# A change to a kernel

A Trainium2 kernel in raw Bass. Each change is traced through the code before it is run; then its result is given, and at the end why.

## The inputs

From the reference program:

~~~python
kernel_name = 'mk_gnn_resnorm_d4_gnn_r8_8b0f88'
~~~

The reference program's inputs, by name, type and shape:

~~~text
x: float32 [12500, 32]
src: int32 [212500]
dst: int32 [212500]
edge_attr_3: float32 [212500, 3]
L0_gnn_W1: float32 [32, 64]
L0_gnn_b1: float32 [64]
L0_gnn_W2: float32 [64, 64]
L0_gnn_b2: float32 [64]
L0_gnn_W3: float32 [64, 64]
L0_gnn_b3: float32 [64]
L0_gnn_W4: float32 [64, 32]
L0_gnn_b4: float32 [32]
L2_gnn_W1: float32 [64, 32, 32]
L2_gnn_R1: float32 [32, 32]
L2_gnn_b1: float32 [32]
L2_gnn_g1: float32 [32]
L2_gnn_be1: float32 [32]
L2_gnn_W2: float32 [64, 32, 32]
L2_gnn_R2: float32 [32, 32]
L2_gnn_b2: float32 [32]
L2_gnn_g2: float32 [32]
L2_gnn_be2: float32 [32]
L2_gnn_W3: float32 [64, 32, 32]
L2_gnn_R3: float32 [32, 32]
L2_gnn_b3: float32 [32]
L2_gnn_g3: float32 [32]
L2_gnn_be3: float32 [32]
L3_gnn_w: float32 [4, 32, 32]
L3_gnn_fc_w: float32 [1, 64]
L3_gnn_fc_b: float32 [1]
L3_gnn_bias: float32 [32]
~~~

## The kernel

This version passes the check below. Parts that the changes do not touch are left out, as marked.

~~~python
from contextlib import ExitStack
import concourse.bass as bass
from concourse import mybir
F32 = mybir.dt.float32
BF16 = mybir.dt.bfloat16
F16 = mybir.dt.float16
F8 = mybir.dt.float8e4
I32 = mybir.dt.int32
ALU = mybir.AluOpType
ACT = mybir.ActivationFunctionType
AX = mybir.AxisListType
DVE = mybir.EngineType.DVE
# ... lines 13 to 16 left out
NT = -(-N // P)
# ... lines 18 to 28 left out
RING = 4
# ... lines 30 to 36 left out
BLOCKS = NT // BT
RCH = ET // P
LINEAR = ["gin1", "gin2", "gcn1", "gcn2"]
LW = 12
KN = 5
KSTEP = 2
PAIR = 40
PN = PAIR * KN
PAIRS = 50
KT = PAIRS * PAIR
KCOLS = KT // P + 1
KC = NT * KN
NCH = 9
HIS = 11
ROWB = NCH * HIS * PN
CHB = HIS * PN
NEAR_HALVES = {"gin1": 24, "gin2": 36, "gcn1": 22, "gcn2": 22}
DENSE = {p: ET - G * n for p, n in NEAR_HALVES.items()}
DENSE_NODES = {"gin1": 9800, "gin2": 8400, "gcn1": PAIRS * PN, "gcn2": PAIRS * PN}
UNIT = 2
UN = UNIT * PN
UNITS = {"gin1": DENSE_NODES["gin1"] // PN, "gin2": DENSE_NODES["gin2"] // UN, "gcn1": DENSE_NODES["gcn1"] // UN,
         "gcn2": DENSE_NODES["gcn2"] // UN}
CUT = 48
SEEN = max(DENSE.values()) + CUT
PIECES = 6
CODE_RING = 8
STEPS = PAIR // KSTEP
# ... lines 65 to 70 stand in the diff
BASIS = KS + K12
STARTS = (0, 352, 704, 1056, 1408)
SIZES = (384, 384, 384, 384, 256)
MOST = max(SIZES)
SEAM = 8
HEADS = 4
SCAL = 2 * HEADS
# ... lines 78 to 90 left out
def chunk_halves(q):
    return STARTS[q] // G, SIZES[q] // G, sum(SIZES[:q]) // G
def near_halves(p):
    return NEAR_HALVES.get(p, HALVES)
class Signal:
    WAY = ["close"]
    def __init__(self, sem, plan, lead=0, wide=None):
        self.sem, self.lead = sem, lead
        self.plans = {"close": plan, "wide": plan if wide is None else wide}
        self.bases = {}
        for way, events in self.plans.items():
            n, self.bases[way] = 0, {}
            for phase in events:
                self.bases[way][phase] = n
                n += events[phase]
    @property
    def plan(self):
        return self.plans[self.WAY[0]]
    def events(self, phase):
        return self.plan[phase]
    def done(self, phase, k):
        return k + (self.bases[self.WAY[0]][phase] + self.lead + 1)
def build(nc, x, src_tile, dst_tile, dst_base, half_base, src_row, dst_ext, attr_tile, gW1, gb1, gW2, gb2, gW3, gb3,
          gW4, gb4, sW, sR, sb_, sg, sbe, aw, fc_w, fc_b, abias, out):
    ctx = ExitStack()
    with ctx:
        def sb(name, shape, dt=F32):
            return ctx.enter_context(nc.sbuf_tensor(name, shape, dt))
        def sem(name):
            return ctx.enter_context(nc.semaphore(name))
# ... lines 121 to 125 left out
        counts_d = nc.dram_tensor("counts_d", [PAIRS, NCH, P, CHB // 2], BF16).ap()
# ... lines 127 to 132 left out
        SPLINE = ["sp1", "sp2", "sp3"]
# ... lines 134 to 156 left out
        staged_counts = nodes[:, 0:ROWB // 2].bitcast(F8).rearrange("p (s n) -> p s n", s=2)
        staged_out = nodes[:, 0:ROWB // 2].bitcast(BF16).rearrange("p (s n) -> p s n", s=2)
        staged_pad = nodes[:, 0:ROWB // 2].rearrange("p (s n) -> p s n", s=2)[:, :, NT * PN // 4:]
        code_i = nodes[:, 0:KC].bitcast(I32)
        near_src = nodes[:, KC:KC + ET + DIST].bitcast(I32)
        pairs_at = KC + ET + DIST
# ... lines 163 to 315 left out
        ps = ctx.enter_context(nc.psum_tensor("ps", [P, 8, 512], F32))
# ... lines 317 to 321 left out
        AGGREGATES = [p for p in PASSES if p != "collect"]
# ... lines 323 to 325 left out
        chunked = sum(SIZES) // G
        onehot_ready = Signal(sem("onehot_ready"), {**{p: near_halves(p) + 1 for p in LINEAR}, "apply": chunked},
                              wide={p: halves + (p in LINEAR) for p in AGGREGATES})
        sums_ready = Signal(sem("sums_ready"), {**near_subs, "apply": chunked * SUBS}, lead=RING * SUBS, wide=every)
        added = Signal(sem("added"), {p: SUB * near_subs[p] for p in LINEAR}, lead=2 * SUB,
                       wide={p: ET for p in AGGREGATES})
        u_ready = Signal(sem("u_ready"), {**made_u, "apply": chunked * SUBS}, lead=RING * SUBS, wide=made_u)
        ut_ps = Signal(sem("ut_ps"), {}, lead=2, wide={p: subs for p in SPLINE})
        ut_ready = Signal(sem("ut_ready"), {}, lead=2, wide={p: subs for p in SPLINE})
        z_ready = Signal(sem("z_ready"), {}, lead=4, wide={p: 2 * subs for p in SPLINE})
        y_ready = Signal(sem("y_ready"), {}, lead=4 * SUBS, wide={p: 2 * subs for p in SPLINE})
        msg_ready = Signal(sem("msg_ready"), {}, wide={p: 2 * subs for p in SPLINE})
        v_ready = Signal(sem("v_ready"), {p: ET for p in SPLINE}, lead=2 * G, wide={})
        mom_ps = Signal(sem("mom_ps"), {p: ET for p in SPLINE}, lead=8, wide={})
        mom_added = Signal(sem("mom_added"), {p: ET for p in SPLINE}, lead=8, wide={})
        mom_zero = Signal(sem("mom_zero"), {p: halves + 2 for p in SPLINE}, wide={})
        agg_ps = Signal(sem("agg_ps"), {p: halves + 1 for p in SPLINE}, lead=2, wide={})
        agg_added = Signal(sem("agg_added"), {**{p: halves + 1 for p in SPLINE}, "apply": chunked}, lead=2, wide={})
# ... lines 344 to 350 stand in the diff
        near_idx_in = sem("near_idx_in")
        firsts_known = sem("firsts_known")
        dst_rows_in = sem("dst_rows_in")
        edges_known = sem("edges_known")
        edges_in = sem("edges_in")
        grid_made = sem("grid_made")
# ... lines 357 to 361 left out
        counts_out = [sem("counts_out0"), sem("counts_out1")]
# ... lines 363 to 365 left out
        basis_made = Signal(sem("basis_made"), {p: halves for p in SPLINE}, wide={})
        hat_step = Signal(sem("hat_step"), {p: 3 * halves for p in SPLINE}, wide={})
# ... lines 368 to 374 left out
        scal_copied = Signal(sem("scal_copied"), {"collect": halves}, lead=RING)
# ... lines 376 to 382 left out
        bas_ready = Signal(sem("bas_ready"), {}, lead=2, wide={"gin1": halves})
# ... lines 384 to 405 left out
        HIDDEN = ["gin1", "gin2"]
        hid_ps = Signal(sem("hid_ps"), {p: BLOCKS for p in HIDDEN})
        hid_ready = Signal(sem("hid_ready"), {p: BLOCKS for p in HIDDEN}, lead=2)
        fm_ps = Signal(sem("fm_ps"), {"gin1": BLOCKS})
        out_ps = Signal(sem("out_ps"), {p: BLOCKS for p in NODE}, lead=2)
        out_done = Signal(sem("out_done"), {p: BLOCKS for p in NODE}, lead=4)
        fm_done = Signal(sem("fm_done"), {"gin1": BLOCKS}, lead=1)
        TURNED = ["x", "gin2", "gcn1", "sp1", "sp2", "sp3", "collect"]
        PROJ = ["sp1", "sp2", "sp3", "collect"]
        tstaged = Signal(sem("tstaged"), {p: BLOCKS for p in TURNED[1:]})
        turned_ps = Signal(sem("turned_ps"), {p: BLOCKS for p in TURNED}, lead=2)
        turned = Signal(sem("turned"), {p: BLOCKS for p in TURNED}, lead=2)
        proj_ps = Signal(sem("proj_ps"), {p: BLOCKS for p in PROJ}, lead=2)
        proj_done = Signal(sem("proj_done"), {p: BLOCKS for p in PROJ}, lead=2)
        to_pe = sem("to_pe")
        from_pe = sem("from_pe")
        to_act = sem("to_act")
        from_act = sem("from_act")
        cstaged = Signal(sem("cstaged"), {}, wide={"rows": SCAL, "tiles": HEADS})
        cturn_ps = Signal(sem("cturn_ps"), {}, lead=2, wide={"rows": SCAL, "tiles": HEADS})
        cturned = Signal(sem("cturned"), {}, lead=1, wide={"rows": SCAL, "tiles": HEADS})
# ... lines 427 to 433 stand in the diff
                eng.sem_inc(s.sem, s.lead)
        def two_ways(eng, rest, counters=()):
            eng.wait_ge(far_known, 1)
            is_far = eng.value_load(far_i[0:1, 0:1], min_val=0, max_val=1)
            before = [c[0] for c in counters]
            with eng.If(is_far == 0):
                Signal.WAY[0] = "close"
                rest(True)
            for c, n in zip(counters, before):
                c[0] = n
            with eng.Else():
                Signal.WAY[0] = "wide"
                rest(False)
            Signal.WAY[0] = "close"
        def ring_uses(p, close, r):
            n = 0
            for q in PASSES[1 if close else 0:PASSES.index(p)]:
                ring = ring_of(q, close)
                n += (near_halves(q) if close else halves) // ring if r < ring else 0
            return n
        def pieces_before(p, r):
            return sum(len(range(r, UNITS[q] * NCH, PIECES)) for q in LINEAR[1:LINEAR.index(p)])
        def moment_place(t):
            at_ = 256 * (t % 2)
            return ps[:, (t // 2) % SUB, at_:at_ + K12 * TW]
        def sums_place(p, s):
            return (6, 64 * (s % 2)) if p == "gin1" else (6 + s % 2, 0)
        def oh_near(p):
            return oh_near1 if p == "gin1" else oh_near2
        def subs_after(p, c):
# ... lines 464 to 469 stand in the diff
        def hold(eng, name, s, value):
            eng.wait_ge(s, value)
            if name == "pool":
                eng.sem_inc(asked_pool, 1)
        def quarter_landed(eng, name, p, r, s, uses):
            hold(eng, name, quarter_in[r][s], uses * (16 * SUB) + 16 * SUB * TURNS * SPLINE.index(p))
        def half_landed(eng, name, p, r, uses):
            if p in SPLINE:
                for s in range(SUBS):
                    quarter_landed(eng, name, p, r, s, uses)
            else:
                hold(eng, name, gathered[p][r], uses * (16 * G))
# ... lines 482 to 512 left out
        def _(sp):
# ... lines 514 to 517 left out
            def store_table(p):
                n = STORES.index(p)
# ... lines 520 to 524 left out
            def index_loads(p, close=True):
                near, ring = close and p in UNITS, ring_of(p, close)
                turns, hpt = (near_halves(p) // RING if near else TURNS), RING
                first = DENSE[p] if near else 0
                with sp.Fori(0, turns) as i:
                    for j in range(hpt):
                        k, r, h = hpt * i + j, j % ring, j % 2
                        tile0 = k * G + first
                        use = (hpt // ring) * i + j // ring
                        if p != "apply":
                            half_landed(sp, "sp", p, r, use)
                            sp.dma_start(idx[:, r, :], src_tile[:, bass.ds(tile0, G)]).then_inc(idx_in[r], 16)
                        if p == "gin1":
                            sp.wait_ge(bas_ready.sem, bas_ready.done(p, k - 2))
                            sp.dma_start(attr[:, h, :, :].rearrange("p t d -> p (t d)"),
                                         attr_tile[:, bass.ds(tile0 * 3, G * 3)]).then_inc(attr_in[h], 16)
                        if p in SPLINE:
                            sp.wait_ge(y_ready.sem, y_ready.done(p, 2 * SUBS * (k - 2) + 2 * SUBS - 1))
                            sp.dma_start(bs[:, h, :, :].rearrange("p t k -> p (t k)"),
                                         basis_d[:, bass.ds(tile0 * BASIS, G * BASIS)]).then_inc(basis_in[h], 16)
                        if p == "apply":
                            sp.wait_ge(u_ready.sem, u_ready.done(p, SUBS * (k - 2) + SUBS - 1))
                            sp.dma_start(rows(p, h).rearrange("p t c -> p (t c)"),
                                         edge_rows[:, bass.ds(tile0 * L3ROW, G * L3ROW)]).then_inc(rows_in[h], 16)
            sp.dma_start(near_idx, src_tile[:, DENSE["gin1"]:ET]).then_inc(near_idx_in, 16)
            def store_pairs():
# ... lines 551 to 557 stand in the diff
                n, e0 = SIZES[q], P * STARTS[q]
                flat_src = src_row.rearrange("p e -> (p e)")
                if q:
                    sp.wait_ge(alpha_made, q)
                for dst, src in ((dst_row, dst_ext[1 + e0:1 + e0 + P * n]), (before_row, dst_ext[e0:e0 + P * n]),
                                 (after_row, dst_ext[2 + e0:2 + e0 + P * n]), (self_row, flat_src[e0:e0 + P * n])):
                    sp.dma_start(dst[:, 0:n].bitcast(I32), src.rearrange("(p e) -> p e", p=P)).then_inc(seg_in, 16)
            def load_rows(q, j):
                first, n, before = chunk_halves(q)
                k, m = first + j, before + j
# ... lines 568 to 582 left out
            def rest(close):
# ... lines 584 to 591 left out
                for p in PASSES[1:-1]:
# ... lines 593 to 596 left out
                    if p == "gcn2" and close:
                        sp.wait_ge(parts_ready, len(UNITS))
                        sp.wait_ge(stored, 16 * PARTS * (STORES.index(p) + 1))
                        sp.dma_start(all_attr, attr_tile).then_inc(all_attr_in, 16)
                    if p == "collect" and close:
                        collect_in_chunks()
                        continue
# ... lines 604 to 615 left out
                if not close:
                    sp.wait_ge(scal_copied.sem, scal_copied.done("collect", halves - 1))
# ... lines 618 to 629 left out
        def _(pool):
# ... lines 631 to 640 left out
            pool.iota(group_i[:, :], pattern=[[KN * P, KCOLS]], base=0, channel_multiplier=KN).then_inc(consts, 1)
            pool.iota(code_i, pattern=[[1, KC]], base=0, channel_multiplier=0).then_inc(consts, 1)
# ... lines 643 to 658 left out
            def gathers(p, close=True):
                near, ring = close and p in UNITS, ring_of(p, close)
                turns, hpt = (near_halves(p) // RING if near else TURNS), RING
                if near and p != "gin1":
                    before = LINEAR[LINEAR.index(p) - 1]
                    for b in range(BLOCKS):
                        cols = slice(b * BN, (b + 1) * BN if b < BLOCKS - 1 else NP + WIN)
                        hold(pool, "pool", out_ps.sem, out_ps.done(before, b))
# ... lines 667 to 675 left out
                def half(k, r, use, held):
                    if p in SPLINE:
                        hold(pool, "pool", u_ready.sem, u_ready.done(p, SUBS * (k - RING) + SUBS - 1))
                    elif p == "collect":
                        hold(pool, "pool", scal_copied.sem, scal_copied.done(p, k - RING))
                        hold(pool, "pool", rows_out[r], 16 * use)
                    else:
                        hold(pool, "pool", sums_ready.sem, sums_ready.done(p, SUBS * (k - ring) + SUBS - 1))
# ... lines 684 to 694 left out
                if close and p == "gin1":
                    hold(pool, "pool", near_idx_in, 16)
                    for k in range(near_halves(p)):
                        half(k, k % ring, k // ring, near_idx)
                    return
                if close and p != "gin2":
                    hold(pool, "pool", all_src_in, 16)
                    for k in range(near_halves(p)):
                        half(k, k % ring, k // ring, all_src[:, DENSE[p] if near else 0:])
                    return
                with pool.Fori(0, turns) as i:
                    for j in range(hpt):
                        half(hpt * i + j, j % ring, (hpt // ring) * i + j // ring, None)
# ... lines 708 to 712 left out
        def _(pe):
# ... lines 714 to 727 left out
            def turns_of_rows(p, k, s):
                g = SUBS * k + s
                hold(pe, "pe", u_ready.sem, u_ready.done(p, g))
                pe.wait_ge(ut_ready.sem, ut_ready.done(p, g - 2))
# ... lines 732 to 734 left out
            def kernels_product(p, k, s, half):
                u = 2 * (SUBS * k + s) + half
                hold(pe, "pe", ut_ready.sem, ut_ready.done(p, SUBS * k + s))
                pe.wait_ge(y_ready.sem, y_ready.done(p, u - 2))
                for q in range(2):
                    last = nc.tensor.matmul(ps[:, 2 + 2 * half + q, :], ut[:, s % 2, 2 * half + q, :],
                                            wk[:, SPLINE.index(p), :, :].rearrange("p k c -> p (k c)"),
# ... lines 742 to 746 left out
            def edge_pass(p):
                with pe.Fori(0, TURNS) as i:
# ... lines 749 to 774 left out
                for q in range(SUB):
                    m = acc_rows(p)
                    last = nc.tensor.matmul(ps[0:m, bank, at_ + q * LW:at_ + (q + 1) * LW], row(q),
                                            oh_near(p)[:, h, s * SUB + q, :], start=True, stop=True)
                last.then_inc(sums_ready.sem, 1)
            def build_counts(n, b, step, ring):
                if b % SUB == 0:
# ... lines 782 to 796 stand in the diff
                        last = nc.tensor.matmul(ps[0:SPLIT1, 7, 256 * h:256 * h + PN], parts1[:, t, 0:SPLIT1],
                                                staged_counts[:, h, t * PN:(t + 1) * PN], start=(t == 0),
                                                stop=(t == NT - 1))
                    if e == STEPS - 1:
                        last.then_inc(pair_used.sem, 1)
                def near(k, y, s, i):
                    if s == 0:
# ... lines 804 to 806 left out
                def turn_(turn, phase, k=None, y=0, i=0):
                    for x in range(2):
                        for e in range(STEPS):
                            f = STEPS * x + e
                            build_counts(TURN_K * turn + KSTEP * f, KSTEP * f, 2 * STEPS * turn + f,
                                         (2 * STEPS * phase + f) % 3)
                            if k is not None and f in NEAR_AT:
                                near(k, y, NEAR_AT.index(f), i)
                            if k is not None or x == 1:
                                dense(2 * turn + (x - 1), 1 - x, e)
# ... lines 817 to 821 left out
            def piece_product(p, c, r, landed, sides, bank):
# ... lines 823 to 825 left out
                for part, m in sides if c < NCH - 1 else sides[::-1]:
                    for t in blocks_:
                        hi = t - c * HIS
                        got = piece(r)[:, :, hi * PN:(hi + 1) * PN]
# ... lines 830 to 833 left out
            def near_pass(p):
                ring = ring_of(p, True)
                sides = [(high_mid, P), (low, HID)] if p == "gin2" else [(parts3g, 3 * C)]
                pe.wait_ge(parts_ready, LINEAR.index(p) + 1)
                for c in range(UNITS[p] * NCH):
                    (u, ch), r = divmod(c, NCH), c % PIECES
# ... lines 840 to 842 left out
                    for k, s in subs_after(p, c):
                        if s == 0:
                            hold(pe, "pe", onehot_ready.sem, onehot_ready.done(p, k))
                            hold(pe, "pe", gathered[p][k % ring], (k // ring + 1) * (16 * G))
                        near_sums(p, k, k % 3, s, lambda q: rows(p, k % ring)[:, s * SUB + q, 0:acc_rows(p)])
            def moments(p):
                l = SPLINE.index(p)
# ... lines 850 to 859 left out
                with pe.Fori(0, HALVES // 2) as i:
# ... lines 861 to 878 left out
            def half_sums(p, q):
                first, n, before = chunk_halves(q)
                with pe.Fori(0, n // 2) as i:
                    for h in range(2):
                        k = 2 * i + (h + before)
# ... lines 884 to 893 left out
            def turn_rows(q):
                first, halves_, _ = chunk_halves(q)
                n, b = SIZES[q], SIZES[q] // P
                hold(pe, "pe", scal_copied.sem, scal_copied.done("collect", first + halves_ - 1))
                for c in range(SCAL):
                    before = SCAL * q + c - 3
# ... lines 900 to 917 left out
            def turn(name):
                proj = {"sp1": rw[:, 0, :], "sp2": rw[:, 1, :], "sp3": rw[:, 2, :], "collect": v8[:, :]}.get(name)
                with pe.Fori(0, BLOCKS // 2) as i:
                    for h in range(2):
                        b = 2 * i + h
                        hold(pe, "pe", tstaged.sem, tstaged.done(name, b))
                        pe.wait_ge(turned.sem, turned.done(name, b - 2))
# ... lines 925 to 934 left out
                    if proj is not None:
                        for h in range(2):
                            b, w = 2 * i + h, proj.shape[-1] // QT
                            hold(pe, "pe", turned.sem, turned.done(name, b))
# ... lines 939 to 943 left out
            def sums_complete(eng, name, p, close):
                if p in added.plan:
                    hold(eng, name, added.sem, added.done(p, added.events(p) - 1))
                if close and p in UNITS:
                    hold(eng, name, unit_added.sem, unit_added.done(p, unit_added.events(p) - 1))
                if p in agg_added.plan:
                    hold(eng, name, agg_added.sem, agg_added.done(p, agg_added.events(p) - 1))
            def node_phase(p, close):
# ... lines 952 to 954 left out
                def hidden_product(b):
                    hold(pe, "pe", hid_ready.sem, hid_ready.done(p, b - (1 if p == "gin1" else 2)))
# ... lines 957 to 964 left out
                for b in range(BLOCKS):
                    if p == "gin1":
                        hold(pe, "pe", hid_ready.sem, hid_ready.done(p, b))
                        hold(pe, "pe", fm_done.sem, fm_done.done(p, b - 1))
# ... lines 969 to 975 left out
                    if p == "gin1":
                        hold(pe, "pe", fm_done.sem, fm_done.done(p, b))
                    if p == "gin2":
                        hold(pe, "pe", hid_ready.sem, hid_ready.done(p, b))
# ... lines 980 to 996 left out
            def chunk_turns(name, n):
                with pe.Fori(0, n // 2) as i:
                    for h in range(2):
                        c = 2 * i + h
                        hold(pe, "pe", cstaged.sem, cstaged.done(name, c))
                        pe.wait_ge(cturned.sem, cturned.done(name, c - 1))
# ... lines 1003 to 1008 left out
            for b in range(BLOCKS):
                pe.wait_ge(turned.sem, turned.done("x", b - 2))
# ... lines 1011 to 1014 left out
            pe.wait_ge(turned.sem, turned.done("x", BLOCKS - 1))
# ... lines 1016 to 1022 left out
            answer(lambda: nc.tensor.transpose(ps[0:1, 7, 0:P], far[:, :], ident[:, :]))
            pe.wait_ge(grid_made, 1)
            for q in range(KCOLS // SUB):
                for part, bank in ((grid_code, q), (grid_lo, 4 + q)):
                    for c in range(SUB):
                        last = nc.tensor.transpose(ps[:, bank, c * P:(c + 1) * P], part[:, q * SUB + c, :], ident[:, :])
                    last.then_inc(grid_turned_ps, 1)
# ... lines 1030 to 1036 stand in the diff
                node_phase("gin1", close)
                answer(lambda: nc.tensor.transpose(ps[:, 7, 0:NT], cnt_rows[:, :], ident[0:NT, 0:NT]))
                for p in LINEAR[1:]:
                    (near_pass if close else edge_pass)(p)
                    node_phase(p, close)
                    if p != "gcn2":
                        turn(p)
                for p in SPLINE:
                    turn(p)
# ... lines 1046 to 1049 left out
                turn("collect")
# ... lines 1051 to 1064 left out
        def _(act):
# ... lines 1066 to 1076 left out
            def turn(name):
                with act.Fori(0, BLOCKS // 2) as i:
                    for h in range(2):
# ... lines 1080 to 1084 left out
                        else:
                            dst, src = acc[0:C, bass.ds(b * BN, BN)], flat(2 * h, BN, C)
                        nc.scalar.activation(dst, src, ACT.Copy).then_inc(turned.sem, 1)
            def hidden(p):
                bias = {"gin1": b1c, "gin2": b3c}[p]
                def relu(b):
# ... lines 1091 to 1093 left out
                    nc.scalar.activation(hid[0:HID, b % 2, :], flat(bank, BN, HID), ACT.Relu,
                                         bias=bias[:, :]).then_inc(hid_ready.sem, 1)
                relu(0)
                for b in range(BLOCKS):
                    if p == "gin1":
# ... lines 1099 to 1101 left out
                        nc.scalar.activation(acc[0:HID, b * BN:(b + 1) * BN], flat(2, BN, HID), ACT.Relu,
                                             bias=b2c[:, :]).then_inc(fm_done.sem, 1)
                    if b + 1 < BLOCKS:
                        relu(b + 1)
            def store_basis():
                with act.Fori(0, HALVES // 2) as i:
                    for h in range(2):
                        k = 2 * i + h
                        act.wait_ge(bas_ready.sem, bas_ready.done("gin1", k))
                        act.dma_start(basis_d[:, bass.ds(k * (G * BASIS), G * BASIS)],
                                      bas[:, h, :, :].rearrange("p t k -> p (t k)")).then_inc(bas_out[h], 16)
            def evict_counts():
                def turn_(turn):
                    for x in range(2):
                        out_ = staged_counts[:, x, 0:NT * PN].rearrange("p (m q w) -> p q m w", q=PAIR, w=KN)
                        for e in range(STEPS):
                            f = STEPS * x + e
                            ring = (2 * STEPS * turn + f) % 3
# ... lines 1120 to 1125 stand in the diff
                                                 ACT.Copy, saturate=False).then_inc(evicted.sem, 1)
                for turn in range(PAIRS // 2):
                    turn_(turn)
            def load_counts(p):
                for c in range(UNITS[p] * NCH):
                    (u, ch), r = divmod(c, NCH), c % PIECES
                    hold(act, "act", piece_used.sem, piece_used.done(p, c - PIECES))
                    act.dma_start(landing(r), counts_d[UNIT * u:UNIT * (u + 1), ch, :, :]
                                  .rearrange("g p n -> p g n")).then_inc(piece_in[r], 16)
            def copy_turned_rows(p):
                with act.Fori(0, HALVES // 2) as i:
                    for h in range(2):
                        for s in range(SUBS):
# ... lines 1139 to 1141 left out
                            nc.scalar.activation(ut[:, s % 2, :, :].rearrange("p t n -> p (t n)"), ps[:, s % 2, :],
                                                 ACT.Copy).then_inc(ut_ready.sem, 1)
            def clear_moments(p):
# ... lines 1145 to 1148 left out
                with act.Fori(0, HALVES // 2) as i:
# ... lines 1150 to 1153 left out
            def collect():
                with act.Fori(0, TURNS) as i:
                    for r in range(RING):
                        k = RING * i + r
                        hold(act, "act", gathered["collect"][r], (i + 1) * (16 * G))
                        act.dma_start(edge_rows[:, bass.ds(k * (G * L3ROW), G * L3ROW)],
                                      rows("collect", r).rearrange("p t c -> p (t c)")).then_inc(rows_out[r], 16)
                        nc.scalar.activation(tilech[:, :, bass.ds(k * G, G)],
                                             rows("collect", r)[:, :, C:L3ROW].rearrange("p t c -> p c t"),
                                             ACT.Copy).then_inc(scal_copied.sem, 1)
            def collect_in_chunks():
                def keep(k):
# ... lines 1166 to 1174 left out
                    last.then_inc(scal_copied.sem, 1)
# ... lines 1176 to 1186 left out
                for q in range(len(STARTS)):
                    done = sum(chunk_halves(q)[:2]) - 1
# ... lines 1189 to 1194 left out
            def chunk_turns(name, n):
                with act.Fori(0, n // 2) as i:
                    for h in range(2):
# ... lines 1198 to 1200 left out
                        if name == "rows":
                            dst = big[:, bass.ds(c * ET, ET)]
                        else:
                            src = src.rearrange("p (r q) -> p r q", r=RCH)
                            dst = nodes[:, bass.ds(c * ET, ET)].rearrange("p (q r) -> p r q", r=RCH)
                        nc.scalar.activation(dst, src, ACT.Copy).then_inc(cturned.sem, 1)
# ... lines 1207 to 1213 left out
            for b in range(BLOCKS):
                act.wait_ge(turned_ps.sem, turned_ps.done("x", b))
                nc.scalar.activation(acc[0:C, b * BN:(b + 1) * BN], flat(2 * (b % 2), BN, C), ACT.Copy).then_inc(turned.sem, 1)
# ... lines 1217 to 1219 left out
            for h in range(2):
                act.sem_inc(counts_out[h], 16)
# ... lines 1222 to 1225 left out
            def rest(close):
# ... lines 1227 to 1232 left out
                if close:
                    for h in range(2):
                        act.wait_ge(counts_out[h], 16 * (1 + PAIRS // 2))
# ... lines 1236 to 1262 left out
        def _(dve):
# ... lines 1264 to 1337 left out
            def turn(name):
                src = {"x": xn[:, :, :], "gin2": tb, "gcn1": tb, "collect": xn[:, :, :]}.get(name, xc[:, :, :])
                with dve.Fori(0, BLOCKS // 2) as i:
                    for h in range(2):
                        b = 2 * i + h
                        hold(dve, "dve", turned_ps.sem, turned_ps.done(name, b - 2))
                        v.tensor_copy(stn[:, h, :, :], src[:, bass.ds(b * BT, BT), :]).then_inc(tstaged.sem, 1)
# ... lines 1345 to 1358 left out
                else:
                    dve.wait_ge(turned.sem, turned.done(name, BLOCKS - 1))
# ... lines 1361 to 1460 left out
            def edge_pass(p):
# ... lines 1462 to 1464 left out
                with dve.Fori(0, TURNS) as i:
                    tl = TurnLink(i, 4 * RING) if p == "gin1" else None
                    for r in range(RING):
                        k, h = RING * i + r, r % 2
                        dve.load(regs, base[0:1, bass.ds(k * G, G)])
                        firsts = [dve.snap(r, min_val=0, max_val=N) for r in regs]
                        if p in SPLINE:
                            half_landed(dve, "dve", p, r, i + 1)
                            hold(dve, "dve", basis_in[h], (2 * i + (r // 2 + 1)) * 16 + 16 * (HALVES // 2) * SPLINE.index(p))
# ... lines 1474 to 1501 left out
            def cut_off(p, op):
                c = min(LINEAR.index(p), len(LINEAR) - 2)
                part = loc[:, DENSE[p]:DENSE[p] + CUT]
                link(v.tensor_tensor(part, part, cuts[:, c, :], op))
            def near_one_hots(p, k, h):
                hold(dve, "dve", sums_ready.sem, sums_ready.done(p, SUBS * (k - 3) + SUBS - 1))
                v.tensor_tensor(oh_near(p)[:, h, :, :], iota_f[:, 0:LW].unsqueeze(1).broadcast_to([P, G, LW]),
                                loc[:, bass.ds(k * G + DENSE[p], G)].unsqueeze(2).broadcast_to([P, G, LW]),
                                ALU.is_equal).then_inc(onehot_ready.sem, 1)
            def firsts_from(tile0, n):
                dve.load(regs[0:n], base[0:1, bass.ds(tile0, n)])
                return [dve.snap(reg, min_val=0, max_val=N) for reg in regs[0:n]]
            def add_near(p, k, s, q, first):
# ... lines 1515 to 1518 left out
                window = acc[0:m, bass.ds(first, LW)]
# ... lines 1520 to 1522 left out
            def code_one_hots(n, b):
                if b % SUB == 0:
                    hold(dve, "dve", built.sem, built.done("gin1", n - SUB - 1))
                    for q in range(SUB):
                        ins = v.tensor_scalar(lo_oh[:, (b // SUB) % 2, q, :], code_iota[:, 0:P],
                                              src_lo[:, bass.ds(n + q, 1)], None, ALU.is_equal)
                    ins.then_inc(lo_made.sem, 1)
                hold(dve, "dve", built.sem, built.done("gin1", n - CODE_RING))
                v.tensor_scalar(code_oh[:, b % CODE_RING, :], code_iota, code[:, bass.ds(n, 1)], None,
                                ALU.is_equal).then_inc(code_made.sem, 1)
            def near_gin1(p):
                def add_pair(j, h, n_added):
                    dve.wait_ge(added.sem, added.done(p, n_added - 1))
                    hold(dve, "dve", pair_used.sem, pair_used.done(p, j))
                    to = acc[0:SPLIT1, bass.ds(j * PN, PN)]
                    v.tensor_tensor(to, to, ps[0:SPLIT1, 7, 256 * h:256 * h + PN], ALU.add).then_inc(unit_added.sem, 1)
                def turn_(turn, k=None, y=0):
                    if k is not None:
# ... lines 1541 to 1546 stand in the diff
                        if from_ == 6:
                            add_pair(2 * turn + (x - 2), x, G * k + 8 * x)
                        s, q = divmod(b - KSTEP * NEAR_AT[0] - CODE_RING, PAIR // 2)
                        if 0 <= s < SUBS and q < SUB:
                            if s % 2 == 0 and q == 0:
                                dve.wait_ge(unit_added.sem, unit_added.done(p, 2 * turn + (x - 2)))
# ... lines 1553 to 1558 stand in the diff
                    turn_(k + 1, k, k % 3)
                add_pair(UNITS[p] - 1, (UNITS[p] - 1) % 2, added.events(p))
            def near_pass(p):
                def add_unit(u, n_added):
                    m = P if p == "gin2" else 3 * C
                    dve.wait_ge(added.sem, added.done(p, n_added - 1))
                    hold(dve, "dve", piece_used.sem, piece_used.done(p, NCH * u + (NCH - 1)))
# ... lines 1566 to 1568 left out
                dve.wait_ge(acc_clear, BLOCKS * LINEAR.index(p))
                near_one_hots(p, 0, 0)
                n_added = 0
                for c in range(UNITS[p] * NCH):
                    u, ch = divmod(c, NCH)
# ... lines 1574 to 1600 left out
            def moments(p):
                def close_one_hots(k, h):
                    v.tensor_tensor(oh_close[:, h, :, :], iota_f[:, 0:TW].unsqueeze(1).broadcast_to([P, G, TW]),
                                    loc[:, bass.ds(k * G, G)].unsqueeze(2).broadcast_to([P, G, TW]),
                                    ALU.is_equal).then_inc(close_made, 1)
                def basis_step(k, h, step):
                    if step:
                        dve.wait_ge(hat_step.sem, hat_step.done(p, 3 * k + step - 1))
                    flat_hat = hat[:, :, :, :].rearrange("p t d k -> p (t d) k")
                    if step == 0:
                        a = all_attr[:, bass.ds(k * (3 * G), 3 * G)]
# ... lines 1612 to 1614 left out
                    elif step == 1:
                        ins = v.scalar_tensor_tensor(flat_hat, flat_hat, -1.0, flat_hat, ALU.mult, ALU.min)
                    elif step == 2:
# ... lines 1618 to 1626 left out
                def one_hot_basis(k, h, t):
                    if t == 0:
                        hold(dve, "dve", close_made, k + (1 + halves * SPLINE.index(p)))
# ... lines 1630 to 1635 left out
                def add_moments(k, h, t, at_):
# ... lines 1637 to 1640 left out
                    to = mom[:, h, :, bass.ds(at_, TW)]
                    got = moment_place(t).rearrange("p (k j) -> p k j", j=TW)
                    v.tensor_tensor(to, to, got, ALU.add).then_inc(mom_added.sem, 1)
                def add_aggregate(k, h):
                    first = dve.value_load(half_prev[0:1, bass.ds(k, 1)], min_val=0, max_val=N)
                    hold(dve, "dve", agg_ps.sem, agg_ps.done(p, k))
                    dve.wait_ge(agg_added.sem, agg_added.done(p, k - 1))
                    to = acc[0:C, bass.ds(first, GW)]
                    v.tensor_tensor(to, to, ps[0:C, 4 + h, 0:GW], ALU.add).then_inc(agg_added.sem, 1)
                def turn_(i, last):
                    for r in range(RING):
# ... lines 1652 to 1655 left out
                        dve.load(regs, offs[0:1, bass.ds(k * G, G)])
# ... lines 1657 to 1698 left out
            def half_sums(p, q):
                first, n, before = chunk_halves(q)
# ... lines 1701 to 1733 left out
            def chunk_turns(name, n):
# ... lines 1735 to 1743 left out
                dve.wait_ge(cturned.sem, cturned.done(name, n - 1))
# ... lines 1745 to 1789 left out
            def attention_chunk(q):
                n = SIZES[q]
                dst, before, after, selfs, own, dstf = (a[:, 0:n] for a in (dst_row, before_row, after_row, self_row,
# ... lines 1793 to 1917 left out
            def rest(close):
# ... lines 1919 to 1926 left out
                if close:
# ... lines 1928 to 1930 left out
                    dve.wait_ge(turned.sem, turned.done("x", BLOCKS - 1))
# ... lines 1932 to 1934 left out
                    dve.wait_ge(unit_added.sem, unit_added.done("gin1", unit_added.events("gin1") - 1))
                    cut_off("gin1", ALU.add)
                    for h in range(2):
                        dve.wait_ge(counts_out[h], 16 * (1 + PAIRS // 2))
                else:
                    dve.wait_ge(turned.sem, turned.done("x", BLOCKS - 1))
                    dve.wait_ge(grid_turned, 2 * KCOLS // SUB)
                    edge_pass("gin1")
                dve.wait_ge(added.sem, added.done("gin1", added.events("gin1") - 1))
# ... lines 1944 to 1954 left out
                dve.wait_ge(fm_done.sem, fm_done.done("gin1", BLOCKS - 1))
# ... lines 1956 to 1981 left out
                for l, p in enumerate(SPLINE):
                    if l == 0:
                        table()
                    else:
                        dve.wait_ge(table_ready, PARTS * (STORES.index(p) + 1))
# ... lines 1987 to 2006 left out
                else:
# ... lines 2008 to 2010 left out
                    dve.wait_ge(scal_copied.sem, scal_copied.done("collect", halves - 1))
# ... lines 2012 to 2061 left out
~~~

## The check

Each version is built for the chip and then run in the instruction-level simulator with its race detector on. The run must end, and the outputs must be finite and agree with the reference within bounds. A version can fail by a data race, a semaphore race, a deadlock, NaN or inf, wrong values, a read of memory that it has not written, or a refusal by the build. The simulator fills memory that was never written with NaN and refuses most reads of bytes that still belong to an earlier tile.

## Change 1, to the kernel above

~~~diff
--- before.py
+++ after.py
@@ -65,6 +65,7 @@
 DENSE_FROM = 3
 TURN_K = 2 * PAIR
 NEAR_AT = (2, 12, 22, 32)
+DVE_STEPS = (7, 16)
 SPLIT1 = 3 * C + 1
 KS = 4
 K12 = KS * KS
@@ -344,7 +345,8 @@
         lo_made = Signal(sem("lo_made"), {"gin1": KT // SUB}, wide={})
         code_made = Signal(sem("code_made"), {"gin1": KT}, wide={})
         built = Signal(sem("built"), {"gin1": KT}, lead=CODE_RING, wide={})
-        evicted = Signal(sem("evicted"), {"gin1": KT // KSTEP}, lead=3, wide={})
+        evicted = Signal(sem("evicted"), {"gin1": PAIRS * (STEPS - len(DVE_STEPS))}, wide={})
+        evicted_dve = Signal(sem("evicted_dve"), {"gin1": PAIRS * len(DVE_STEPS)}, wide={})
         pair_used = Signal(sem("pair_used"), {"gin1": UNITS["gin1"]}, lead=2, wide={})
         piece_used = Signal(sem("piece_used"), {p: UNITS[p] * NCH for p in LINEAR[1:]}, lead=PIECES, wide={})
         unit_added = Signal(sem("unit_added"), UNITS, lead=4, wide={})
@@ -427,7 +429,7 @@
         LEADS = {"pe": [sums_ready, ut_ps, z_ready, mom_ps, agg_ps, out_ps, turned_ps, proj_ps, cturn_ps],
                  "dve": [added, u_ready, y_ready, v_ready, mom_added, agg_added, bas_ready, out_done, proj_done,
                          unit_added],
-                 "act": [ut_ready, hid_ready, fm_done, turned, cturned, scal_copied, evicted]}
+                 "act": [ut_ready, hid_ready, fm_done, turned, cturned, scal_copied]}
         LEADS["pe"] += [built, piece_used, pair_used]
         def lead_in(eng, name):
             for s in LEADS[name]:
@@ -464,6 +466,13 @@
             total, chunks = near_halves(p) * SUBS, (UNITS[p] - 1) * NCH
             first, last = (max(n - NCH, 0) * total // chunks for n in (c, c + 1))
             return [divmod(m, SUBS) for m in range(first, last)]
+        def await_evicted(eng, name, step):
+            j, e = divmod(step, STEPS)
+            if e in DVE_STEPS:
+                hold(eng, name, evicted_dve.sem, evicted_dve.done("gin1", j * len(DVE_STEPS) + DVE_STEPS.index(e)))
+            else:
+                before = sum(d < e for d in DVE_STEPS)
+                hold(eng, name, evicted.sem, evicted.done("gin1", j * (STEPS - len(DVE_STEPS)) + e - before))
         def dense_blocks(e):
             n = STEPS - DENSE_FROM
             return range(NT * (e - DENSE_FROM) // n, NT * (e - DENSE_FROM + 1) // n) if e >= DENSE_FROM else range(0)
@@ -551,7 +560,8 @@
                 with sp.Fori(0, PAIRS // 2) as i:
                     for h in range(2):
                         j = 2 * i + h
-                        sp.wait_ge(evicted.sem, evicted.done("gin1", STEPS * j + (STEPS - 1)))
+                        sp.wait_ge(evicted.sem, (j + 1) * (STEPS - len(DVE_STEPS)))
+                        sp.wait_ge(evicted_dve.sem, (j + 1) * len(DVE_STEPS))
                         sp.dma_start(counts_d[bass.ds(j, 1), :, :, :].rearrange("g c p n -> p (g c) n"),
                                      staged_out[:, h, :].rearrange("p (c n) -> p c n", c=NCH)).then_inc(counts_out[h], 16)
             def load_segments(q):
@@ -782,15 +792,16 @@
                     hold(pe, "pe", lo_made.sem, lo_made.done("gin1", n // SUB if isinstance(n, int) else step * KSTEP // SUB))
                 for q in range(KSTEP):
                     hold(pe, "pe", code_made.sem, code_made.done("gin1", n + q))
-                    if q == 0:
-                        pe.wait_ge(evicted.sem, evicted.done("gin1", step - 3))
+                    if q == 0 and step >= 3:
+                        await_evicted(pe, "pe", step - 3)
                     nc.tensor.matmul(ps[:, 2 * ring + q, 0:KC], lo_oh[:, (b // SUB) % 2, (b + q) % SUB, :],
                                      code_oh[:, (b + q) % CODE_RING, :], start=True, stop=True).then_inc(built.sem, 1)
             def near_gin1(p):
                 def dense(j, h, e):
                     blocks_ = dense_blocks(e)
                     if e == DENSE_FROM:
-                        hold(pe, "pe", evicted.sem, evicted.done(p, STEPS * j + (STEPS - 1)))
+                        await_evicted(pe, "pe", STEPS * j + (STEPS - 1))
+                        await_evicted(pe, "pe", STEPS * j + DVE_STEPS[-1])
                         hold(pe, "pe", unit_added.sem, unit_added.done(p, j - 2))
                         pe.sem_inc(asked_pe, 1)
                     for t in blocks_:
@@ -1030,7 +1041,8 @@
             def rest(close):
                 (near_gin1 if close else edge_pass)("gin1")
                 if close:
-                    pe.wait_ge(evicted.sem, evicted.done("gin1", KT // KSTEP - 1))
+                    await_evicted(pe, "pe", KT // KSTEP - 1)
+                    await_evicted(pe, "pe", KT // KSTEP - STEPS + DVE_STEPS[-1])
                 else:
                     pe.wait_ge(grid_turned, 8)
                 pe.wait_ge(loads, 16 * len(LOADS))
@@ -1120,6 +1132,8 @@
                             if e == 0:
                                 hold(act, "act", counts_out[x], 16 * turn + 16)
                                 hold(act, "act", pair_used.sem, pair_used.done("gin1", 2 * turn + (x - 2)))
+                            if e in DVE_STEPS:
+                                continue
                             act.wait_ge(built.sem, built.done("gin1", TURN_K * turn + (KSTEP * f + KSTEP - 1)))
                             nc.scalar.activation(out_[:, KSTEP * e:KSTEP * (e + 1), :, :],
                                                  ps[:, 2 * ring:2 * ring + KSTEP, 0:KC].rearrange("p q (m w) -> p q m w", w=KN),
@@ -1541,6 +1555,10 @@
                         firsts = firsts_from(k * G + DENSE[p], G)
                     for b in range(TURN_K):
                         code_one_hots(TURN_K * turn + b, b)
+                        for x in range(2):
+                            for e in DVE_STEPS:
+                                if b == KSTEP * (STEPS * x + e) + KSTEP + CODE_RING - 1:
+                                    evict_step(turn, x, e)
                         if k is None:
                             continue
                         x, from_ = divmod(b, PAIR)
@@ -1553,6 +1571,16 @@
                             add_near(p, k, s, q, firsts[SUB * s + q])
                         if b == PAIR:
                             near_one_hots(p, k + 1, (y + 1) % 3)
+                def evict_step(turn, x, e):
+                    step = STEPS * (2 * turn + x) + e
+                    ring = step % 3
+                    hold(dve, "dve", counts_out[x], 16 * turn + 16)
+                    hold(dve, "dve", pair_used.sem, pair_used.done(p, 2 * turn + (x - 2)))
+                    dve.wait_ge(built.sem, built.done(p, KSTEP * step + KSTEP - 1))
+                    out_ = staged_counts[:, x, 0:NT * PN].rearrange("p (m q w) -> p q m w", q=PAIR, w=KN)
+                    v.tensor_copy(out_[:, KSTEP * e:KSTEP * (e + 1), :, :],
+                                  ps[:, 2 * ring:2 * ring + KSTEP, 0:KC].rearrange("p q (m w) -> p q m w", w=KN), saturate=False)\
+                     .then_inc(evicted_dve.sem, 1)
                 near_one_hots(p, 0, 0)
                 turn_(0)
                 for k in range(near_halves(p)):
~~~

### Trace

1. Hunks, in order.
 - Constants: `DVE_STEPS = (7, 16)` is new.
 - Semaphores: `evicted` drops to `PAIRS * (STEPS - len(DVE_STEPS))` events with no lead; `evicted_dve` is new with `PAIRS * len(DVE_STEPS)` events.
 - `LEADS["act"]` loses `evicted`.
 - `await_evicted` maps a global step to one of the two semaphores.
 - `store_pairs` (SP) waits on both semaphores before it reads `staged_out`.
 - PE `build_counts` and `dense`: the waits go through `await_evicted`; PSUM banks 0 to 5 and `staged_counts` are guarded by them.
 - PE `rest`: the final wait becomes two.
 - ACT `evict_counts`: `continue` for steps 7 and 16.
 - DVE `turn_`: calls `evict_step` at chosen values of `b`.
 - DVE `evict_step`: new `tensor_copy` from banks `2 * ring` and `2 * ring + 1` into `staged_counts`, incrementing `evicted_dve`.

2. Constants. `PAIR` = 40 and `KSTEP` = 2, so `STEPS` = 20. `TURN_K` = 80 and `CODE_RING` = 8. `PAIRS` = 50, so there are 25 turns of two pairs, 40 steps per turn. `evicted` plans 50 * 18 = 900 and `evicted_dve` plans 50 * 2 = 100. Both start at base 0 with lead 0, so `done("gin1", k)` is k + 1.

3. Is the removed lead of 3 still waited for? The old lead covered `evicted.done("gin1", step - 3)` for steps 0 to 2. The new guard is `if q == 0 and step >= 3`, so those steps do not wait. `evicted` is out of `LEADS["act"]`, and its lead is 0. This is consistent.

4. `await_evicted` by hand. Step 0 gives `evicted` 1. Step 6 gives 7. Step 7 gives `evicted_dve` 0 * 2 + 0 + 1 = 1. Step 8 gives `before` = 1 and `evicted` 8. Step 16 gives `evicted_dve` 2. Step 19 gives `before` = 2 and `evicted` 18. Step 27 (pair 1, e = 7) gives `evicted_dve` 3. Step 36 (pair 1, e = 16) gives `evicted_dve` 4. Step 999 gives `evicted` 900. The mapping agrees with ACT skipping e = 7 and e = 16, provided DVE produces two increments per pair.

5. `step >= 3` and `divmod` need a Python integer. Is the PE turn an integer? The calls of PE `turn_` stand in lines left out. The `isinstance(n, int)` test allows other values, while DVE and ACT call their `turn_` from `range`. The printed lines do not settle it, so nothing is rested on it.

6. SP: `(j + 1) * 18` and `(j + 1) * 2`. Pair 0 waits for 18 and 2, pair 1 for 36 and 4, pair 49 for 900 and 100. Each matches the full plan up to that pair.

7. `evict_step` operands. VectorE may read PSUM and write SBUF, as the Trainium skill states in its PSUM access table. The view is the same as ACT's view of `staged_counts`, with one PSUM tensor input. Whether `tensor_copy` takes `saturate=False` is not decided by the printed lines. Ring: `step % 3` with step = 40 * turn + 20 * x + e equals ACT's `(2 * STEPS * turn + f) % 3`. Step 7 uses ring 1, banks 2 and 3.

8. Is there a bank conflict with the PE? Step 7 is read after `built.done(p, 15)`, and the PE refills ring 1 at step 10 only after `await_evicted(7)`. ACT reads the banks of other rings. Sums use banks 6 and 7. The read is ordered on both sides.

9. Is `staged_counts` half x free before DVE writes? `evict_step` holds `counts_out[x]` at `16 * turn + 16` and `pair_used` at pair `2 * turn + (x - 2)`, the two conditions ACT holds at e = 0. The half is free.

10. When does DVE issue each `evict_step`? The line is `if b == KSTEP * (STEPS * x + e) + KSTEP + CODE_RING - 1` inside `for b in range(TURN_K)`, so b runs 0 to 79.
 - x = 0, e = 7: 14 + 2 + 7 = 23.
 - x = 0, e = 16: 32 + 9 = 41.
 - x = 1, e = 7: 2 * 27 + 9 = 63.
 - x = 1, e = 16: 2 * 36 + 9 = 81.
 The last value exceeds 79. Does another place issue this step? A later turn calls `evict_step(turn, x, e)` with its own `turn`, and b starts again at 0. `near_gin1` on DVE runs `near_one_hots`, `turn_(0)`, the `turn_(k + 1, k, k % 3)` loop and `add_pair`; no other call is printed. ACT skips e = 16 by `continue`. So e = 16 of every odd pair is evicted by nobody.

11. Are the first three reachable? At b = 23, `code_one_hots` has already waited for `built.done("gin1", 15)`, the same event `evict_step` needs for step 7 (KSTEP * 7 + 1 = 15). So the first copy does not stall. b = 41 needs code 33 = 41 - 8, and b = 63 needs 55 = 63 - 8. Turn 0 therefore leaves `evicted_dve` at 3.

12. PE in turn 0, x = 1. The `dense(0, 0, e)` part at e = 3 waits for step 19 and step 16, which is `evicted_dve` 2: met. At step 30 it waits for step 27, value 3: met. At step 39 (`q == 0`) it calls `await_evicted(36)`, which needs `evicted_dve` >= 4. The value is 3.

13. Can a later DVE copy supply the fourth increment? DVE goes on to turn 1, whose first copy is at b = 23, n = 103. Before it, `code_one_hots` waits for `built.done("gin1", n - 8)`. The PE has built codes 0 to 77 (steps 0 to 38), so code one-hots pass up to n = 85. At n = 86 DVE needs code 78, which belongs to step 39. PE waits for DVE and DVE waits for PE. `lo_oh` waits of the same kind only stop DVE sooner.

14. Remaining places. SP for pair 1 waits for `evicted_dve` 4 and stalls too. ACT stalls at step 39 on `built`. No engine left running increments `evicted_dve`.

15. Forecast. The fault is the missing eviction at b = 81, outside `range(TURN_K)`. It is met on every schedule in the first turn on the close path, before any wrong count could reach an output. The PE stops at step 39 and DVE at n = 86 at the latest. An unseen builder objection, such as to `saturate` on the copy or a non-integer PE turn, is possible but not shown. The expected failure is a deadlock.

Verdict before the run: it deadlocks (chance of passing: 2 in 100).

### Result

The version deadlocked.

~~~text
DeadlockException: Deadlock detected!
simulate(): machine quiescent with 29 timeline(s) still parked — deadlock:
  core 0 I-1588: parked on SemWait { wait: SyncWait { sync_type: semaphore, id: 101, ant_name: Some("sums_ready"), wait_mode: sem_ge_imm, wait_value: Some(20), wait_reg: None }, receive_overhead_ns: 8 }
  core 0 I-28814: parked on SemWait { wait: SyncWait { sync_type: semaphore, id: 119, ant_name: Some("evicted_dve"), wait_mode: sem_ge_imm, wait_value: Some(4), wait_reg: None }, receive_overhead_ns: 29 }
  core 0 I-59142: parked on SemWait { wait: SyncWait { sync_type: semaphore, id: 117, ant_name: Some("built"), wait_mode: sem_ge_imm, wait_value: Some(88), wait_reg: None }, receive_overhead_ns: 8 }
[cut]
~~~

## Trying a fix

Step 10 of the trace found this fault: `evict_step` for x = 1, e = 16 falls at b = 81, outside `range(TURN_K)`. The message shows it as the wait for `evicted_dve` at 4, with code 79 then missing for the wait on `built` at 88. The message is cut. A repair must issue that copy within its own turn.

~~~diff
--- before.py
+++ after.py
@@ -1558,5 +1558,5 @@
                         for x in range(2):
                             for e in DVE_STEPS:
-                                if b == KSTEP * (STEPS * x + e) + KSTEP + CODE_RING - 1:
+                                if b == min(KSTEP * (STEPS * x + e) + KSTEP + CODE_RING - 1, TURN_K - 1):
                                     evict_step(turn, x, e)
                         if k is None:
~~~

The fourth copy now comes at b = 79, after all 80 codes of the turn have been issued. It waits for code 73 of step 36, which the PE builds without that copy, so step 39 can go on. The other three copies stay at 23, 41 and 63, and both plans total 900 and 100. The risk is a fault first reached past turn 0, such as one between the DVE and ACT writes of `staged_counts`; their bytes are disjoint. Chance of passing: 85 in 100.

The patched version passed the check.

The run confirms that the added bound closes the deadlock and that no second fault follows under the check; the patched version was not run on a chip. It cures the fault and keeps steps 7 and 16 on DVE. It gives up a little slack: at b = 79 DVE has waited only for code 71, and the copy now holds it until code 73. No other place needs mending. The sentence before the patch that a repair must issue the copy within its own turn is too strict: DVE still passes n = 80 to 83 of the next turn, so a call for the old turn at b = 1 of the next one, with one more call after the last turn, would also come in time.

## Why change 1 failed

The rule comes from the code: every step that ACT skips needs an `evict_step` call that DVE reaches before it must itself wait for something that the copy holds back. Here no `b` of any turn made the call for x = 1, e = 16. Before the change ACT evicted all 20 steps of a pair in its own loop, with no trigger tied to `b`, so no step could be missed.

The waits are ordinary semaphore waits, so a chip would hang too; the Trainium skill's page on debugging hangs names unsatisfiable semaphore waits as a cause.

The trace in hindsight. Step 10 decided it, by finding 81 outside `range(TURN_K)`; step 12 followed it to the value 4.

Step 13, "code one-hots pass up to n = 85", is false. `SUB` is 4 (the waits `2 * KCOLS // SUB` and 8 agree, with `KCOLS` 16), and n = 84 first holds `built` for code 84 - 4 - 1 = 79, so DVE stops there with 83 the last one made. The last sentence of the step allows for such an earlier stop, and the deadlock is the same.

Step 14, "SP for pair 1 waits for `evicted_dve` 4", is false. SP waits first for `evicted` 36, and ACT has given only 18 + 17 = 35.

The runs settle the doubts of steps 5 and 7: both versions were built with `saturate=False` on the copy and with the PE steps used there. Step 5 rightly rested nothing on left-out lines.

To carry over. When work is moved to another engine and triggered by equality with a delayed loop index, compute the trigger for the last item of the loop and check that it lies inside the range, or that a later trip and a tail after the loop issue the item before any wait on the way depends on it. Then compare the increments per trip with the waits.
